# A change to a kernel

A Trainium2 kernel in raw Bass. Each change is traced through the code before it is run; then its result is given, and at the end why.

## The inputs

From the reference program:

~~~python
kernel_name = 'mk_perceiver_d2_seqx_r8_306e96'
~~~

The reference program's inputs, by name, type and shape:

~~~text
x: float32 [64, 32, 256]
ctx_2048: float32 [64, 257, 256]
itok_BxS_0_1023: int32 [64, 32]
mask_Bx1xSxS_fk0: float32 [64, 1, 32, 32]
L0_xattn_Wq: float32 [256, 256]
L0_xattn_Wk: float32 [256, 256]
L0_xattn_Wv: float32 [256, 256]
L0_xattn_Wo: float32 [256, 256]
L0_xattn_gate: float32 [1, 32, 1, 1]
L0_attn_Wq: float32 [256, 256]
L0_attn_bq: float32 [256]
L0_attn_Wk: float32 [256, 256]
L0_attn_bk: float32 [256]
L0_attn_Wv: float32 [256, 256]
L0_attn_bv: float32 [256]
L0_attn_Wo: float32 [256, 256]
L0_attn_bo: float32 [256]
L0_ffn_w1: float32 [1024, 256]
L0_ffn_g1: float32 [256]
L0_ffn_w2: float32 [1024, 256]
L0_ffn_g2: float32 [256]
L0_ffn_w3: float32 [256, 1024]
L0_ffn_g3: float32 [1024]
L1_xattn_W_kvc: float32 [256, 64]
L1_xattn_W_dq: float32 [256, 96]
L1_xattn_W_uq: float32 [96, 2048]
L1_xattn_W_qr: float32 [96, 1024]
L1_xattn_W_uk: float32 [64, 2048]
L1_xattn_W_kr: float32 [64, 64]
L1_xattn_W_uv: float32 [64, 2048]
L1_xattn_W_o: float32 [2048, 256]
L1_attn_Wq: float32 [256, 256]
L1_attn_bq: float32 [256]
L1_attn_Wk: float32 [256, 256]
L1_attn_bk: float32 [256]
L1_attn_Wv: float32 [256, 256]
L1_attn_bv: float32 [256]
L1_attn_Wo: float32 [256, 256]
L1_attn_bo: float32 [256]
L1_attn_truth_gate: float32 [1]
L1_attn_balance_gate: float32 [1]
L1_attn_order_gate: float32 [1]
L1_attn_justice_gate: float32 [1]
L1_attn_harmony_gate: float32 [1]
L1_ffn_router_w: float32 [8, 256]
L1_ffn_gate_w: float32 [8, 512, 256]
L1_ffn_up_w: float32 [8, 512, 256]
L1_ffn_down_w: float32 [8, 256, 512]
~~~

## The kernel

This version passes the check below. Parts that the changes do not touch are left out, as marked.

~~~python
from contextlib import ExitStack
import numpy as np
import concourse.bass as bass
from concourse import mybir
F32 = mybir.dt.float32
BF16 = mybir.dt.bfloat16
I32 = mybir.dt.int32
ALU = mybir.AluOpType
ACT = mybir.ActivationFunctionType
AX = mybir.AxisListType
P = 128
HID = 256
KT = HID // P
B = 64
S = 32
NT = B * S // P
BT = P // S
# ... lines 18 to 25 left out
G0, HA, D0 = 8, 4, 8
# ... lines 27 to 33 left out
    def __init__(self, sem, per, base=0):
        self.sem, self.per, self.base = sem, per, base
    def at(self, turn, count):
        return turn * self.per + (count + self.base)
class Chain:
    def __init__(self, sem, per):
        self.sem, self.per = sem, per
        self.turn, self.n = 0, 0
    def at(self, turn):
        self.turn, self.n = turn, 0
# ... lines 44 to 54 left out
def build(nc, d, out):
    root = ExitStack()
    def signal(name, per=1):
        return Signal(root.enter_context(nc.semaphore(name)), per)
    risen = {}
    def shared(name, per, turns):
        sem, base = risen[name] if name in risen else (root.enter_context(nc.semaphore(name)), 0)
        risen[name] = (sem, base + per * turns)
        return Signal(sem, per, base)
# ... lines 64 to 67 left out
    ps = root.enter_context(nc.psum_tensor("ps", [P, 8, 512], F32))
# ... lines 69 to 113 left out
            def sb(name, shape, dt=F32):
                return mem.enter_context(nc.sbuf_tensor(name, shape, dt))
            phases.append(make(sb))
    def adapter_attention(sb):
# ... lines 118 to 129 left out
        ctail = sb("a_ctail", [P, KT, B * G0])
        xn = sb("a_xn", [P, 2, HID])
        xnT = sb("a_xnT", [P, 2, KT, P])
        q_all = sb("a_q", [P, KT, B * S])
        k_all = sb("a_k", [P, KT, B * S])
        v_self = sb("a_vself", [P, NT, HID])
        v_tail = sb("a_vtail", [P, 4, HID])
        t1 = sb("a_t1", [P, HID])
        t2 = sb("a_t2", [P, HID])
        oT_all = sb("a_oT", [P, KT, B * S])
        cT = [sb(f"a_cT{j}", [P, KT, LC]) for j in range(2)]
        kT = [sb(f"a_kT{j}", [P, KT, LK]) for j in range(2)]
        v = [sb(f"a_v{j}", [P, 2, HID]) for j in range(2)]
        vbd = [sb(f"a_vbd{j}", [P, KT, P]) for j in range(2)]
        vt = [sb(f"a_vt{j}", [G0, HID]) for j in range(2)]
        qbd = [sb(f"a_qbd{j}", [P, KT, HA, S]) for j in range(2)]
        pr = [sb(f"a_pr{j}", [P, G0, LC]) for j in range(2)]
        pT = [sb(f"a_pT{j}", [P, 2, 2, P]) for j in range(2)]
        pTs = sb("a_pTs", [P, KT, P])
        pTt = sb("a_pTt", [G0, P])
        nm = [sb(f"a_nm{j}", [P, G0]) for j in range(2)]
        ssum = [sb(f"a_ssum{j}", [P, 2, G0]) for j in range(2)]
        rr = [sb(f"a_rr{j}", [P, 2, G0]) for j in range(2)]
        ratio = [sb(f"a_ratio{j}", [P, G0]) for j in range(2)]
        sf = [sb(f"a_sf{j}", [P, G0, S]) for j in range(2)]
        sfm = sb("a_sfm", [P, G0])
        ra = [sb(f"a_ra{j}", [P, G0, HA, D0]) for j in range(2)]
        r4 = [sb(f"a_r4{j}", [P, KT, P]) for j in range(2)]
        ow = sb("a_ow", [P, KT, HA, S])
        ot = sb("a_ot", [P, 2, KT, P])
        w_loaded = shared("w_loaded", 16 * 10, 1)
        gate_ready, wvg_ready, vbd_zeroed = signal("a_gate_ready"), signal("a_wvg_ready"), signal("a_vbd_zeroed", 2)
        vt_psum, vt_ready = signal("a_vt_psum"), signal("a_vt_ready")
        xn_ready, xT_psum, xT_ready = shared("xn_ready", 1, NT), shared("xT_psum", 1, NT), shared("xT_ready", 1, NT)
        qk_psum, rope_done = shared("qk_psum", 1, NT), signal("a_rope_done", 2)
# ... lines 165 to 171 stand in the diff
        score_psum, max_ready, self_out = shared("score_psum", 4, B), shared("max_ready", 4, B), signal("a_self_out", 4)
        exp_done, self_sub, self_exp = shared("exp_done", 4, B), shared("both_self_sub_v_psum", 1, B), shared("both_self_exp_v_ready", 1, B)
        sum_link = chain("a_sum_link", 2)
        ratio_ready, scaled, ra_ready = shared("both_ratio_ready_sub_done_r2_done", 1, B), shared("both_scaled_exp_done_z_half", 1, B), shared("both_ra_ready_p_ready_z_ready", 1, B)
        sub_link = chain("a_sub_link", 2)
        t_psum, t_out = shared("t_psum", 4, B), shared("t_out", 4, B)
        st_psum, st_out, r_psum, r_out = shared("both_st_psum_o_ready_kn_out", 1, B), signal("a_st_out"), signal("a_r_psum"), signal("a_r_out")
        pv_psum, st_done, w_done, o_out = (shared("pv_psum", 4, B), signal("a_st_done"), signal("a_w_done"),
                                           shared("o_out", 1, B))
        ot_ready, y_psum = shared("ot_ready", 1, NT), shared("y_psum", 1, NT)
        QK_BANK = ((1, 2), (3, 4))
        VS_BANK, VT_BANK = (5, 6), 5
        Y_BANK = (1, 3)
        S_BANK, T_BANK, P_BANK, O_BANK = (0, 2), (4, 5), 6, 7
        def rows(g):
            return slice(S * (g % HA), S * (g % HA) + S)
        def sp(eng):
            for dst, name in ((wqk, "a_wqk"), (wv, "a_wv"), (wo, "a_wo"), (rope, "a_rope"), (hmask, "a_hmask"),
                              (own, "a_own"), (tmask, "a_tmask"), (gate, "a_gate"), (ctail, "a_ctail"),
                              (amask, "a_amask")):
                eng.dma_start(dst[:], d[name]).then_inc(w_loaded.sem, 16)
            for j in range(2):
                eng.dma_start(cT[j][:, :, :], d["ctx"][j]).then_inc(ctx_loaded[j].sem, 16)
            eng.wait_ge(vbd_zeroed.sem, vbd_zeroed.at(1, 0))
            eng.wait_ge(vt_ready.sem, vt_ready.at(1, 0))
            eng.wait_ge(vs_ready.sem, vs_ready.at(NT, 0))
            for b in range(B):
                j, at = b % 2, S * (b % BT)
                if b >= 2:
                    eng.wait_ge(st_done.sem, st_done.at(b - 1, 0))
                for r in range(HA):
                    own_rows = v_self[at:at + S, b // BT, :].rearrange("p (m r e) -> p m r e", m=KT, r=HA)
                    eng.dma_start(vbd[j][rows(r), :, rows(r)], own_rows[:, :, r, :]).then_inc(vb_loaded[j].sem, 16)
                at = G0 * (b % 16)
                eng.dma_start(vt[j][:, :], v_tail[at:at + G0, b // 16, :]).then_inc(vb_loaded[j].sem, 16)
                if b + 2 < B:
                    eng.wait_ge(v_psum.sem, v_psum.at(b, 1))
                    eng.dma_start(cT[j][:, :, :], d["ctx"][b + 2]).then_inc(ctx_loaded[j].sem, 16)
        def pool(eng):
# ... lines 211 to 227 left out
            def step(b, j):
                copies(b + 1, 1 - j)
                shares(b - 1, 1 - j)
# ... lines 231 to 234 left out
            with eng.Fori(1, B // 2 - 1) as i:
# ... lines 236 to 239 left out
        def scalar(act):
# ... lines 241 to 253 left out
            with act.Fori(0, NT // 2 - 1) as i:
# ... lines 255 to 263 left out
            def values_out(b, j):
                act.wait_ge(v_psum.sem, v_psum.at(b, 1))
                act.activation(v[j][:, :, :], ps[:, P_BANK, :].rearrange("p (c e) -> p c e", c=2), ACT.Copy)\
                    .then_inc(v_out.sem, 1)
# ... lines 268 to 286 left out
            def step(b, j, ahead=True):
                at = b if isinstance(b, int) else 2 * BT
                exps(b, j, 0, at < 2)
                values_out(b, j)
                exps(b, j, 1, at < 2)
                if ahead:
                    keys_out(b + 1, 1 - j, 0, at < 1)
                exps(b, j, 2, at < 2)
                if at > 0:
                    shares_turned(b - 1)
                if ahead:
                    keys_out(b + 1, 1 - j, 1, at < 1)
                exps(b, j, 3, at < 2)
                if at > 0:
                    scales_turned(b - 1, 1 - j, at < 3)
                act.wait_ge(self_sub.sem, self_sub.at(b, 1))
                act.activation(sf[j][:, :, :], sf[j][:, :, :], ACT.Exp).then_inc(self_exp.sem, 1)
# ... lines 304 to 307 left out
            with act.Fori(1, B // 2 - 1) as i:
# ... lines 309 to 320 left out
            with act.Fori(1, NT // 2) as i:
                for j in range(2):
                    stage(i * 2 + j, j)
        def vector(dve):
# ... lines 325 to 329 left out
            with dve.Fori(0, NT) as t:
# ... lines 331 to 359 left out
            with dve.Fori(0, NT // 2 - 1) as i:
# ... lines 361 to 407 left out
            def step(b, j, scores=True):
                at = b if isinstance(b, int) else 2 * BT
                for u in range(4):
                    if scores:
                        score_out(b, j, u, at < 2)
                    if u == 0 and at > 1:
                        combine(b - 2, j)
                    if at > 0:
                        turn_out(b - 1, u, at < 2)
                    if u == 0 and at > 0:
                        sums(b - 1, 1 - j)
                if scores:
                    sub(b, j)
            for b in range(3):
                step(b, b % 2)
            with dve.Fori(1, B // 2 - 1) as i:
# ... lines 424 to 428 left out
            with dve.Fori(0, NT // 2) as i:
# ... lines 430 to 432 left out
        def tensor(pe):
# ... lines 434 to 469 left out
            with pe.Fori(0, NT // 2 - 1) as i:
# ... lines 471 to 476 left out
            def keys(b, j, m, pair):
                if m == 0:
                    pe.wait_ge(ctx_loaded[j].sem, ctx_loaded[j].at(pair + 1, 0))
                    pe.wait_ge(v_out.sem, v_out.at(b, 0))
# ... lines 481 to 486 left out
            def values(b, j):
                pe.wait_ge(k_out.sem, k_out.at(b, 2))
                for c in range(2):
                    for k in range(KT):
                        ins = pe.matmul(ps[:, P_BANK, c * HID:c * HID + HID], lhsT=cT[j][:, k, c * P:c * P + P],
                                        rhs=wvg[:, k, :], start=(k == 0), stop=(k == KT - 1))
                ins.then_inc(v_psum.sem, 1)
# ... lines 494 to 534 left out
            def weigh(b, j, u):
                pe.wait_ge(t_out.sem, t_out.at(b, u + 1))
                if u == 0:
                    pe.wait_ge(v_out.sem, v_out.at(b, 1))
                    pe.wait_ge(w_done.sem, w_done.at(b, 0))
                for c in range(2):
                    for k in range(2):
                        g = 2 * u + k
                        m = g // HA
                        ins = pe.matmul(ps[rows(g), O_BANK, m * P:m * P + P], lhsT=v[j][:, c, g * S:g * S + S],
                                        rhs=pT[u % 2][:, k, c, :], start=(m == 0 and c == 0), stop=(m == 1 and c == 1),
                                        skip_group_check=True)
                ins.then_inc(pv_psum.sem, 1)
            def weigh_shares(b, j, pair):
                pe.wait_ge(st_out.sem, st_out.at(b, 1))
                pe.wait_ge(vb_loaded[j].sem, vb_loaded[j].at(pair + 1, 0))
# ... lines 551 to 556 left out
            def step(b, j, pair, scores=True, ahead=True):
                at = b if isinstance(b, int) else 2 * BT
                for u in range(4):
                    if scores:
                        score(b, j, u, at < 1)
                    if u == 0 and at > 1:
                        weigh(b - 2, j, 3)
                    if u == 0 and scores:
                        values(b, j)
                    if u >= 2 and ahead:
                        keys(b + 1, 1 - j, u - 2, pair)
                    if at > 0:
                        turn(b - 1, 1 - j, u, at < 2)
                        if u > 0:
                            weigh(b - 1, 1 - j, u - 1)
                        if u == 2:
                            turn_shares(b - 1, 1 - j)
                        if u == 3:
                            turn_scales(b - 1, 1 - j)
                            weigh_shares(b - 1, 1 - j, pair - 1)
# ... lines 577 to 581 left out
            with pe.Fori(1, B // 2 - 1) as i:
# ... lines 583 to 586 left out
            weigh(B - 1, 1, 3)
# ... lines 588 to 594 left out
            with pe.Fori(0, NT // 2) as i:
# ... lines 596 to 599 left out
    def self_attention(sb):
# ... lines 601 to 620 left out
        qk_psum, qk_ready, v_psum, v_ready = (shared("qk_psum", 1, NT), shared("qk_ready", 4, NT), shared("both_self_sub_v_psum", 1, NT),
# ... lines 622 to 624 left out
        pT_psum, pT_ready, o_psum, o_ready, y_psum = (shared("pT_psum", 1, NT), shared("pT_ready", 1, NT), shared("o_psum", 1, NT),
# ... lines 626 to 633 left out
        def scalar(act):
            act.wait_ge(w_loaded.sem, w_loaded.at(1, 0))
            norm_scalar(act, n)
            def front(t):
                act.wait_ge(xT_psum.sem, xT_psum.at(t, 1))
                act.wait_ge(v_psum.sem, v_psum.at(t, 0))
# ... lines 640 to 646 left out
            def values_out(t):
                act.wait_ge(v_psum.sem, v_psum.at(t, 1))
                act.wait_ge(o_psum.sem, o_psum.at(t, 0))
                act.activation(v[:, :], ps[:, 2, 0:HID], ACT.Copy).then_inc(v_ready.sem, 1)
            def back(t, more=True):
                act.wait_ge(sub_done.sem, sub_done.at(t, 1))
                act.activation(sc[:, :, :], sc[:, :, :], ACT.Exp).then_inc(exp_done.sem, 1)
                if more:
# ... lines 655 to 658 left out
                act.wait_ge(o_psum.sem, o_psum.at(t, 1))
                act.activation(oT[:, :, :], ps[:, 6, 0:HID].rearrange("p (k c) -> p k c", k=KT), ACT.Copy)\
                    .then_inc(o_ready.sem, 1)
                if more:
# ... lines 663 to 665 left out
            with act.Fori(0, NT - 1) as t:
                back(t)
            back(NT - 1, False)
        def vector(dve):
# ... lines 670 to 700 left out
            with dve.Fori(1, NT - 1) as t:
# ... lines 702 to 707 left out
        def tensor(pe):
            pe.wait_ge(w_loaded.sem, w_loaded.at(1, 0))
            def front(t):
# ... lines 711 to 722 left out
                pe.wait_ge(v_ready.sem, v_ready.at(t, 0))
                for k in range(KT):
                    pe.matmul(ps[:, 2, 0:HID], lhsT=xnT[:, k, :], rhs=wv[:, k, :], start=(k == 0), stop=False)
                pe.matmul(ps[:, 2, 0:HID], lhsT=ones[0:1, :], rhs=bvo[0:1, 0, :], start=False, stop=True)\
                    .then_inc(v_psum.sem, 1)
# ... lines 728 to 734 left out
            def back(t):
# ... lines 736 to 740 left out
                pe.wait_ge(v_ready.sem, v_ready.at(t, 1))
# ... lines 742 to 745 left out
                ins.then_inc(o_psum.sem, 1)
# ... lines 747 to 753 left out
            with pe.Fori(0, NT - 1) as t:
# ... lines 755 to 759 left out
    def ternary_ffn(sb):
# ... lines 761 to 805 left out
        def pool(eng):
# ... lines 807 to 809 left out
            with eng.Fori(0, NT) as t:
# ... lines 811 to 814 left out
        def scalar(act):
# ... lines 816 to 829 left out
            def back(t, more=True):
# ... lines 831 to 836 left out
                if more:
# ... lines 838 to 843 left out
            with act.Fori(0, NT - 1) as t:
# ... lines 845 to 848 left out
        def vector(dve):
# ... lines 850 to 923 left out
            with dve.Fori(1, NT - 1) as t:
# ... lines 925 to 932 left out
        def tensor(pe):
# ... lines 934 to 966 left out
            with pe.Fori(0, NT - 1) as t:
# ... lines 968 to 972 left out
    def latent_attention(sb):
# ... lines 974 to 1023 left out
        v_psum, v_out = shared("v_psum", 1, B), shared("v_out", 1, B)
# ... lines 1025 to 1033 left out
        TURN_BANK, Y_BANK = (0, 2), (4, 5)
        S_BANK, T_BANK, O_BANK, P_BANK = (0, 2), (4, 5), 6, 7
# ... lines 1036 to 1040 left out
        def sp(eng):
# ... lines 1042 to 1049 left out
            with eng.Fori(1, B // 2) as i:
                for j in range(2):
                    eng.wait_ge(v_psum.sem, v_psum.at(i * 2 + (j - 1), 0))
                    eng.dma_start(cT[j][:, :, :], d["ctx"][i * 2 + j]).then_inc(ctx_loaded[j].sem, 16)
        AHEAD = BT + 1
        def steps(eng, step):
            for b in range(BT):
                step(b, b, 0, (b + 1) // 2)
            with eng.Fori(0, (B - 4 * BT) // (2 * BT)) as i:
# ... lines 1059 to 1062 left out
        def pool(eng):
# ... lines 1064 to 1071 left out
            def step(b, s, tile, pair):
                if not (isinstance(b, int) and b == B - 1):
                    key_sum(b + 1, (s + 1) % 2)
                if not (isinstance(b, int) and b >= B - AHEAD):
                    query_sum(b + AHEAD, (s + AHEAD) // BT % 2, (s + 1) % BT)
# ... lines 1077 to 1080 left out
        def scalar(act):
# ... lines 1082 to 1098 left out
            with act.Fori(0, NT // 2 - 1) as i:
# ... lines 1100 to 1114 left out
            def step(b, s, tile, pair):
                j, first = s % 2, isinstance(b, int) and b < 2
                for u in range(2):
                    act.wait_ge(max_ready.sem, max_ready.at(b, u + 1))
                    if u == 0 and not first:
                        act.wait_ge(t_psum.sem, t_psum.at(b - 1, 0))
                    for k in range(2):
                        g = 2 * u + k
                        ins = act.activation(pr[j][:, g, :], st[u][:, k, :], ACT.Exp, bias=nm[u][:, k:k + 1],
                                             accum_out=sm[j][:, g:g + 1])
                    ins.then_inc(exp_done.sem, 1)
                    if not (isinstance(b, int) and b == 0):
                        turn_out(b - 1, u, first)
                if not (isinstance(b, int) and b == B - 1):
                    distances(b + 1, 1 - j, isinstance(b, int) and b == 0)
# ... lines 1130 to 1146 left out
            with act.Fori(0, NT // 2 - 1) as i:
# ... lines 1148 to 1152 left out
        def vector(dve):
# ... lines 1154 to 1158 left out
            with dve.Fori(0, NT // 2) as i:
# ... lines 1160 to 1181 left out
            def values_out(b, j, first):
                dve.wait_ge(v_psum.sem, v_psum.at(b, 1))
# ... lines 1184 to 1186 left out
                dve.tensor_tensor(v3[j][:, :, :], spread(ps[0:G1, T_BANK[1], 2 * P:2 * P + KVC], 1, G1),
                                  spread(own3[:, :], 2, KVC), ALU.mult).then_inc(v_out.sem, 1)
# ... lines 1189 to 1220 left out
            def step(b, s, tile, pair):
                j, n = s % 2, b if isinstance(b, int) else BT
                window(b, j, n == 0)
                scores_out(b, 0, n == 0)
                if n > 0:
                    recip(b - 1, 1 - j)
                if n > 1:
                    combine(b - 2, j)
                values_out(b, j, n < 2)
                if n < B - 1:
                    keys_out(b + 1, 1 - j, n == 0)
                scores_out(b, 1, n == 0)
                if n > 0:
                    last_out(b - 1, n == 1)
                if n < B - AHEAD:
                    if n >= BT - 1:
                        dve.wait_ge(score_psum.sem, score_psum.at(b + 1 - (s + 1) % BT, 0))
                    queries_out(b + AHEAD, (s + AHEAD) // BT % 2, (s + 1) % BT, False)
# ... lines 1239 to 1246 left out
            with dve.Fori(0, NT // 2) as i:
# ... lines 1248 to 1250 left out
        def tensor(pe):
# ... lines 1252 to 1281 left out
            with pe.Fori(0, NT // 2 - 1) as i:
# ... lines 1283 to 1287 left out
            def keys(b, j, pair, first=False):
                pe.wait_ge(ctx_loaded[j].sem, ctx_loaded[j].at(pair + 1, 0))
# ... lines 1290 to 1306 left out
            def values(b, j, first):
                if not first:
                    pe.wait_ge(t3_out.sem, t3_out.at(b - 1, 0))
                for c in range(2):
                    for k in range(KT):
                        pe.matmul(ps[:, T_BANK[1], P + c * KVC:P + c * KVC + KVC], lhsT=cT[j][:, k, c * P:c * P + P],
                                  rhs=kw[:, k, 0:KVC], start=(k == 0), stop=(k == KT - 1))
                for k in range(KT):
                    ins = pe.matmul(ps[0:G1, T_BANK[1], 2 * P:2 * P + KVC], lhsT=cT[j][:, k, LAST:LC].to_broadcast([P, G1]),
                                    rhs=kw[:, k, 0:KVC], start=(k == 0), stop=(k == KT - 1))
                ins.then_inc(v_psum.sem, 1)
# ... lines 1318 to 1325 left out
            def turn_last(b, j, values):
                pe.wait_ge(v_out.sem, v_out.at(values, 1))
# ... lines 1328 to 1340 left out
            def weigh(b, j, u):
                if u == 0:
                    pe.wait_ge(t3_out.sem, t3_out.at(b, 1))
                    pe.wait_ge(v_out.sem, v_out.at(b, 1))
                    pe.wait_ge(o_out.sem, o_out.at(b, 0))
                    pe.matmul(ps[:, O_BANK, 0:HID], lhsT=pT3[:, :], rhs=v3[j][:, :, :].rearrange("p g c -> p (g c)"),
                              start=True, stop=False)
                pe.wait_ge(t_out.sem, t_out.at(b, u + 1))
                for k in range(2):
                    g = 2 * u + k
                    dst = ps[:, O_BANK, g * KVC:g * KVC + KVC]
                    pe.matmul(dst, lhsT=pT[u][:, k, 0, :], rhs=vc[j][:, 0, :], start=False, stop=False)
                    ins = pe.matmul(dst, lhsT=pT[u][:, k, 1, :], rhs=vc[j][:, 1, :], start=False,
                                    stop=(g == G1 - 1))
                ins.then_inc(pv_psum.sem, 1)
            def step(b, s, tile, pair):
                j, n = s % 2, b if isinstance(b, int) else BT
                score(b, j, 0, s, n == 0)
                if n > 1:
                    weigh(b - 2, j, 1)
                values(b, j, n == 0)
                if n > 0:
                    turn(b - 1, 1 - j, 0)
                if n < B - 1:
                    keys(b + 1, 1 - j, pair)
                score(b, j, 1, s, n == 0)
                if n > 0:
                    turn_last(b - 1, 1 - j, b)
                if n < B - AHEAD:
                    queries(b + AHEAD, (s + 1) % BT, tile + (2 if s % BT == BT - 1 else 1), b + 1)
                if n > 0:
                    turn(b - 1, 1 - j, 1)
                    weigh(b - 1, 1 - j, 0)
# ... lines 1374 to 1377 left out
            weigh(B - 2, 0, 1)
            turn(B - 1, 1, 0)
            turn_last(B - 1, 1, B - 1)
            weigh(B - 1, 1, 0)
            turn(B - 1, 1, 1)
            weigh(B - 1, 1, 1)
# ... lines 1384 to 1401 left out
                ins.then_inc(y_psum.sem, 1)
            for j in range(2):
                turn_o(j, j, first=True)
            project(0, 0, first=True)
            with pe.Fori(0, NT // 2 - 1) as i:
                for j in range(2):
                    turn_o(i * 2 + (j + 2), j)
                    project(i * 2 + (j + 1), 1 - j)
            project(NT - 1, 1)
        return dict(sp=sp, pool=pool, scalar=scalar, vector=vector, tensor=tensor)
    phase(latent_attention)
    def gated_attention(sb):
        n = 4
        D = 16
        NH = NH1
        DV = D + 1
        wqk = sb("e_wqk", [P, 2, KT, HID])
        wv = sb("e_wv", [P, KT, HID])
        wo = sb("e_wo", [P, KT, HID])
        bqk = sb("e_bqk", [P, 2 * KT])
        bvT = sb("e_bvT", [P, KT, P])
        bo = sb("e_bo", [1, HID])
        head = sb("e_head", [P, BT])
        odd = sb("e_odd", [P, 2])
        bonus = sb("e_bonus", [P, S])
        gates = sb("e_gates", [P, 5])
        sg = sb("e_sg", [P, 5])
        gc = sb("e_gc", [P, 5])
        gs = sb("e_gs", [P, 1])
        ob = sb("e_ob", [P, S])
        bq = sb("e_bq", [P, KT])
        bk = sb("e_bk", [P, KT, 2])
        yb = sb("e_yb", [P, HID])
        xn = sb("e_xn", [P, HID])
        xnT = sb("e_xnT", [P, KT, P])
# ... lines 1437 to 1444 stand in the diff
        u = sb("e_u", [P, NH, S])
        dif = sb("e_dif", [P, NH, S - 1])
        tt = sb("e_tt", [P, NH, S])
        f = sb("e_f", [P, NH, S])
        pr = sb("e_pr", [P, NH, S])
        pT = sb("e_pT", [P, HA, P])
        ow = sb("e_ow", [P, HID])
        oT = sb("e_oT", [P, KT, P])
        rc = sb("e_rc", [P, 12, NH])
        kn2 = sb("e_kn2", [P, NH])
        kn = sb("e_kn", [P, NH])
        half = sb("e_half", [P, NH])
# ... lines 1457 to 1468 stand in the diff
        t_done, exp_in, exp_done = (shared("both_up_psum_t_done", 1, NT), shared("both_sil_done_exp_in", 2, NT),
                                    shared("both_h_ready_exp_done", 2, NT))
        dif_done, u_done = shared("both_ms_done_dif_done", 1, NT), shared("both_hs_in_u_done", 1, NT)
        kn_ready, z_half, z_ready = (shared("both_hs_done_kn_ready", 1, NT), shared("both_scaled_exp_done_z_half", 1, NT),
                                     shared("both_ra_ready_p_ready_z_ready", 1, NT))
        ln_in, ln_done = shared("both_nh_ready_ln_in", 1, NT), shared("both_nhT_psum_ln_done", 1, NT)
        pT_psum, pT_ready, o_psum = shared("pT_psum", 1, NT), shared("pT_ready", 1, NT), shared("o_psum", 1, NT)
        r2_done, o_ready = shared("both_ratio_ready_sub_done_r2_done", 1, NT), shared("o_out", 1, NT)
        oT_psum, oT_ready, y_psum = shared("oT_psum", 1, NT), shared("oT_ready", 1, NT), shared("y_psum", 1, NT)
        xb_done = shared("both_h3_ready_xb_done", 1, NT)
        (MAX, MEAN, SE, SU, RSE, LSE, AD, TMAX, T1, T2, CON, LOW) = range(12)
        S_BANK, X_BANK, QK_BANK, V_BANK, PT_BANK, O_BANK, Y_BANK = 0, 2, 3, 4, 5, 6, 7
        KN_AT = HID
        def tokens(b):
            return slice(S * b, S * b + S)
        def sp(eng):
            for dst, name in ((wqk, "e_wqk"), (wv, "e_wv"), (wo, "e_wo"), (bqk, "e_bqk"), (bvT, "e_bvT"), (bo, "e_bo"),
                              (head, "e_head"), (odd, "e_odd"), (bonus, "e_bonus"), (gates, "e_gates")):
                eng.dma_start(dst[:], d[name]).then_inc(w_loaded.sem, 16)
# ... lines 1488 to 1502 stand in the diff
            eng.wait_ge(yb_ready.sem, yb_ready.at(0, 1))
            def keys(t):
                eng.wait_ge(qk_ready.sem, qk_ready.at(t, 3 * KT))
                eng.wait_ge(kn_psum.sem, kn_psum.at(t, 0))
                eng.tensor_tensor(kk[:, :, :, :], kx[:, :, :, :], kx[:, :, :, :], ALU.mult).then_inc(kk_ready.sem, 1)
            def step(t, more):
                eng.wait_ge(kn_out.sem, kn_out.at(t, 1))
                eng.tensor_tensor(kn[:, :], kn2[:, :], half[:, :], ALU.pow).then_inc(kn_ready.sem, 1)
                if more:
                    keys(t + 1)
                eng.tensor_tensor(x_all[:, t, :], x_all[:, t, :], yb[:, :], ALU.add).then_inc(xb_done.sem, 1)
            keys(0)
            with eng.Fori(0, NT - 1) as t:
                step(t, True)
            step(NT - 1, False)
        def scalar(act):
            act.wait_ge(w_loaded.sem, w_loaded.at(1, 0))
            act.activation(sg[:, :], gates[:, :], ACT.Sigmoid).then_inc(sig_done.sem, 1)
            norm_scalar(act, n)
            act.wait_ge(bias_ready.sem, bias_ready.at(1, 0))
            act.wait_ge(zeroed.sem, zeroed.at(1, 0))
            def turned(t):
                act.wait_ge(xT_psum.sem, xT_psum.at(t, 1))
                act.activation(xnT[:, :, :], ps[:, X_BANK, 0:HID].rearrange("p (k c) -> p k c", k=KT), ACT.Copy)\
                    .then_inc(xT_ready.sem, 1)
            def queries_keys(t):
                act.wait_ge(qk_psum.sem, qk_psum.at(t, 1))
                for m in range(KT):
                    act.activation(q[:, m, :], ps[:, QK_BANK, m * P:m * P + P], ACT.Identity, bias=bq[:, m:m + 1],
                                   scale=1.0 / np.sqrt(D)).then_inc(qk_ready.sem, 1)
                for m in range(KT):
# ... lines 1534 to 1544 stand in the diff
                if not first:
                    act.wait_ge(dif_done.sem, dif_done.at(t, 0))
                    act.wait_ge(t_done.sem, t_done.at(t, 0))
                act.activation(sc[:, :, :].rearrange("p (j n) k -> p j (n k)", j=2), ps[:, S_BANK:S_BANK + 2, 0:HID], ACT.Copy).then_inc(sc_ready.sem, 1)
                act.wait_ge(kn_psum.sem, kn_psum.at(t, 1))
                if not first:
                    act.wait_ge(kn_ready.sem, kn_ready.at(t, 0))
                act.activation(kn2[:, :], ps[:, V_BANK, KN_AT:KN_AT + NH], ACT.Copy).then_inc(kn_out.sem, 1)
            def shares(t):
                act.wait_ge(pT_psum.sem, pT_psum.at(t, 1))
                act.activation(pT[:, :, :], ps[:, PT_BANK, :].rearrange("p (g q) -> p g q", g=HA), ACT.Copy)\
                    .then_inc(pT_ready.sem, 1)
            def outputs(t):
# ... lines 1558 to 1564 stand in the diff
                    shares(t - 1)
                act.wait_ge(exp_in.sem, exp_in.at(t, 1))
# ... lines 1567 to 1573 stand in the diff
                    outputs(t - 1)
                act.wait_ge(exp_in.sem, exp_in.at(t, 2))
                act.activation(pr[:, :, :], f[:, :, :], ACT.Exp).then_inc(exp_done.sem, 1)
                if more:
# ... lines 1578 to 1589 stand in the diff
            dve.wait_ge(w_loaded.sem, w_loaded.at(1, 0))
            dve.tensor_scalar(bq[:, :], bqk[:, 0:KT], 1.0 / np.sqrt(D), None, ALU.mult).then_inc(bias_ready.sem, 1)
            dve.tensor_tensor(bk[:, :, :], spread(bqk[:, KT:], 2, 2), spread(odd[:, :], 1, KT), ALU.mult)\
                .then_inc(bias_ready.sem, 1)
            norm_vector(dve, n)
            dve.wait_ge(sig_done.sem, sig_done.at(0, 1))
            def normal(t, first=False):
                if not first:
                    dve.wait_ge(xT_psum.sem, xT_psum.at(t, 0))
                normed(dve, xn[:, :], t).then_inc(xn_ready.sem, 1)
            normal(0, True)
            normal(1)
            for k, c in enumerate((-0.01, 0.1 / float(np.log(S)), 1.0, 0.1, -0.1 / (S - 1))):
                ins = dve.tensor_scalar(gc[:, k:k + 1], sg[:, k:k + 1], c, None, ALU.mult)
            glink.link(dve, ins)
            glink.link(dve, dve.tensor_scalar(ob[:, :], bonus[:, :], gc[:, 2:3], None, ALU.mult))
            glink.link(dve, dve.tensor_scalar(gs[:, :], gc[:, 3:4], -1.0, 1.0, ALU.mult, ALU.add))
            glink.end()
            dve.wait_ge(yb_psum.sem, yb_psum.at(0, 1))
            dve.tensor_copy(yb[:, :], ps[:, Y_BANK, 0:HID]).then_inc(yb_ready.sem, 1)
            def scaled(t):
                dve.wait_ge(o_psum.sem, o_psum.at(t, 1))
                o = ps[:, O_BANK, 0:NH * DV].rearrange("p (n e) -> p n e", e=DV)
                dve.reciprocal(r2[:, :], o[:, :, D]).then_inc(r2_done.sem, 1)
                dve.wait_ge(r2_done.sem, r2_done.at(t, 1))
                dve.tensor_tensor(ow[:, :].rearrange("p (n e) -> p n e", e=D), o[:, :, 0:D], spread(r2[:, :], 2, D),
                                  ALU.mult).then_inc(o_ready.sem, 1)
            def added(t):
                dve.wait_ge(y_psum.sem, y_psum.at(t, 1))
                dve.wait_ge(xb_done.sem, xb_done.at(t, 1))
                add_to_x(dve, n, t, ps[:, Y_BANK, 0:HID])
            def step(t, prev=True, more=True, more2=True):
                link.at(t)
                dve.wait_ge(sc_ready.sem, sc_ready.at(t, 1))
                link.link(dve, dve.tensor_reduce(rc[:, MAX, :], sc[:, :, :], AX.X, ALU.max))
                if prev:
# ... lines 1626 to 1633 left out
                if prev:
# ... lines 1635 to 1663 left out
                if prev:
                    added(t - 1)
            step(0, prev=False)
            with dve.Fori(1, NT - 2) as t:
                step(t)
            step(NT - 2, more2=False)
            step(NT - 1, more=False, more2=False)
            scaled(NT - 1)
            added(NT - 1)
        def tensor(pe):
# ... lines 1674 to 1689 left out
                            ins = pe.matmul(ps[:, QK_BANK, at:at + P], lhsT=wqk[:, w, k, m * P:m * P + P],
                                            rhs=xnT[:, k, :], start=(k == 0), stop=(k == KT - 1))
                ins.then_inc(qk_psum.sem, 1)
            def project_v(t, first=False):
                pe.wait_ge(qk_ready.sem, qk_ready.at(t, 3 * KT))
                if not first:
                    pe.wait_ge(sc_ready.sem, sc_ready.at(t, 0))
                    pe.wait_ge(kn_out.sem, kn_out.at(t, 0))
                for k in range(KT):
                    ins = pe.matmul(ps[:, V_BANK, 0:HID], lhsT=xnT[:, k, :], rhs=wv[:, k, :],
                                    start=(k == 0), stop=(k == KT - 1))
                ins.then_inc(v_psum.sem, 1)
            def score(t, half):
                for i in range(BT):
                    for b in range(BT):
                        r = 2 * ((b + i) % 2) + half
                        m = i // 2
                        at = (half * KT + m) * 2 * S
                        ins = pe.matmul(ps[tokens(b), S_BANK + r // 2, at:at + 2 * S], lhsT=q[tokens(r), m, tokens(b)],
                                        rhs=kx[tokens(r), m, :, tokens(b)], start=True, stop=True)
                ins.then_inc(s_psum.sem, 1)
                if half == 0:
                    pe.wait_ge(s_psum.sem, s_psum.at(t, 1))
            def norms(t):
                pe.wait_ge(kk_ready.sem, kk_ready.at(t, 1))
                pe.wait_ge(v_ready.sem, v_ready.at(t, 1))
                for m in range(KT):
                    for o in range(2):
                        at = m * 2 + o
                        ins = pe.matmul(ps[:, V_BANK, KN_AT + at:KN_AT + NH:HA], lhsT=kk[:, m, o, :],
                                        rhs=head[:, :], start=True, stop=True)
                ins.then_inc(kn_psum.sem, 1)
            def turn_p(t):
                pe.wait_ge(exp_done.sem, exp_done.at(t, 2))
                for g in range(HA):
# ... lines 1725 to 1738 stand in the diff
                layer_wait(pe, n + 1, t)
                for k in range(KT):
                    ins = pe.transpose(ps[:, Y_BANK, HID + k * P:HID + k * P + P], ow[:, k * P:k * P + P], ident[:, :])
                ins.then_inc(oT_psum.sem, 1)
            def output(t):
                pe.wait_ge(oT_ready.sem, oT_ready.at(t, 1))
                for k in range(KT):
# ... lines 1746 to 1759 stand in the diff
                if prev:
                    turn_o(t - 1)
                if more:
                    norms(t + 1)
                    score(t + 1, 1)
                if prev:
                    output(t - 1)
            turn_x(0)
            project(0)
            project_v(0, True)
            score(0, 0)
# ... lines 1771 to 1782 stand in the diff
    phase(gated_attention)
    def experts(sb):
        n = 5
        IK = IE // P
        NW = 3 * NE
        WE = KT * IE
        wf = sb("f_wf", [P, 8, WE])
        wt = sb("f_wt", [P, NW, WE], BF16)
        neg = sb("f_neg", [P, 2, WE])
        negd = sb("f_negd", [P, WE])
        wr = sb("f_wr", [P, KT, NE])
        asum = sb("f_asum", [P, NW])
        ws = sb("f_ws", [P, 4, NW])
        ec = sb("f_ec", [P, 2, NE])
        xn = sb("f_xn", [P, HID])
        xnT = sb("f_xnT", [P, KT, P])
        lg = sb("f_lg", [P, 6, NE])
        ls = sb("f_ls", [P, 8])
        cmp_ = sb("f_cmp", [P, 2, NE, NE])
        lower = sb("f_lower", [P, NE, NE])
        cmb = [sb(f"f_cmb{j}", [P, NE]) for j in range(2)]
        nxf = sb("f_nxf", [P, HID])
        nx = sb("f_nx", [P, HID], BF16)
        nxT = [sb(f"f_nxT{j}", [P, KT, P], BF16) for j in range(2)]
        xs = sb("f_xs", [P, 4])
        kf = [sb(f"f_kf{j}", [P, NE]) for j in range(2)]
        rg = [sb(f"f_rg{j}", [P, IE]) for j in range(2)]
        rg2 = [sb(f"f_rg2{j}", [P, IE]) for j in range(2)]
        act_ = [sb(f"f_act{j}", [P, IE]) for j in range(2)]
        ams = [sb(f"f_ams{j}", [P, 6]) for j in range(4)]
        magic = sb("f_magic", [P, 1])
        nh = [sb(f"f_nh{j}", [P, IE], BF16) for j in range(2)]
        nhT = [sb(f"f_nhT{j}", [P, IK, P], BF16) for j in range(2)]
        wr_loaded = signal("f_wr_loaded", 32)
# ... lines 1817 to 1834 left out
        def tiles(eng, parts, step):
# ... lines 1836 to 1838 left out
            with eng.Fori(0, NT // 2 - 1) as i:
# ... lines 1840 to 1849 left out
        def pool(eng):
# ... lines 1851 to 1857 left out
            with eng.Fori(0, NT) as t:
# ... lines 1859 to 1864 left out
        def scalar(act):
# ... lines 1866 to 1883 left out
            def step(t, s, more, first=False):
                for e in range(NE if more else NE + LAG):
                    if e < NE:
                        j = e % 2
                        act.wait_ge(up_psum.sem, up_psum.at(t, e + 1))
                        if not (first and e < 2):
                            act.wait_ge(sq_done.sem, sq_done.at(t, e - 1))
                        act.activation(rg[j][:, :], ps[:, 2 + 2 * j, :], ACT.Relu).then_inc(rg_done.sem, 1)
                    k = e - 2
                    if k < NE and not (first and k < 0):
                        act.wait_ge(hT_psum.sem, hT_psum.at(t, k + 1))
                        if not (first and k < 2):
                            act.wait_ge(y_psum.sem, y_psum.at(t, k - 1))
                        act.activation(nhT[k % 2][:, :, :], ps16[:, 6, 0:512].rearrange("p (k c) -> p k c", k=IK),
                                       ACT.Copy).then_inc(hT_ready.sem, 1)
                    k = e - 1
                    if k < NE and not (first and k < 0):
                        act.wait_ge(size_done.sem, size_done.at(t, k + 1))
                        act.activation(act_[k % 2][:, :], act_[k % 2][:, :], ACT.Identity, bias=magic[:, 0:1],
                                       scale=ams[k % 4][:, 3:4]).then_inc(q_done.sem, 1)
                    if 2 <= e <= 4 and more:
                        parts[e - 2](t + 1, 1 - s)
# ... lines 1906 to 1910 left out
        def vector(dve):
# ... lines 1912 to 1976 left out
            def step(t, s, more, first=False):
# ... lines 1978 to 1997 left out
                for e in range(NE if more else NE + LAG):
# ... lines 1999 to 2022 left out
                    if e in (1, 4, 5) and more:
                        parts[(1, 4, 5).index(e)](t + 1, 1 - s)
                elink.end()
                if not more:
# ... lines 2027 to 2031 left out
        def tensor(pe):
# ... lines 2033 to 2056 left out
            def step(t, s, more, first=False):
                pe.wait_ge(nxT_ready.sem, nxT_ready.at(t, 1))
                for e in range(NE if more else NE + LAG):
# ... lines 2060 to 2086 left out
                    if 2 <= e <= 3 and more:
# ... lines 2088 to 2190 left out
    at = np.arange(HID).reshape(KT, BT, 2, 16)
# ... lines 2192 to 2218 left out
~~~

## The check

Each version is built for the chip and then run in the instruction-level simulator with its race detector on. The run must end, and the outputs must be finite and agree with the reference within bounds. A version can fail by a data race, a semaphore race, a deadlock, NaN or inf, wrong values, a read of memory that it has not written, or a refusal by the build. The simulator fills memory that was never written with NaN and refuses most reads of bytes that still belong to an earlier tile.

## Change 1, to the kernel above

~~~diff
--- before.py
+++ after.py
@@ -165,7 +165,7 @@
         vs_psum, vs_ready = signal("a_vs_psum"), signal("a_vs_ready")
         rope_link = chain("a_rope_link", 4)
         ctx_loaded = [shared(f"ctx_loaded{j}", 16, B // 2) for j in range(2)]
-        vb_loaded = [signal(f"a_vb_loaded{j}", 16 * 5) for j in range(2)]
+        vb_loaded = [shared(f"vb_loaded{j}", 16 * 5, B // 2) for j in range(2)]
         self_copied = signal("a_self_copied", 2)
         k_psum, k_out = shared("k_psum", 2, B), signal("a_k_out", 2)
         v_psum, v_out = shared("v_psum", 1, B), shared("v_out", 1, B)
@@ -1437,8 +1437,8 @@
         q = sb("e_q", [P, KT, P])
         kx = sb("e_kx", [P, KT, 2, P])
         kk = sb("e_kk", [P, KT, 2, P])
-        vs = sb("e_vs", [P, BT, HA, DV])
-        vb = sb("e_vb", [P, BT, HA, HA * DV])
+        vs = [sb(f"e_vs{j}", [P, BT, HA, DV]) for j in range(2)]
+        vb = [sb(f"e_vb{j}", [P, BT, HA, HA * DV]) for j in range(2)]
         sc = sb("e_sc", [P, NH, S])
         w1 = sb("e_w1", [P, NH, S])
         w2 = sb("e_w2", [P, NH, S])
@@ -1457,12 +1457,12 @@
         z = sb("e_z", [P, 2, NH])
         r2 = sb("e_r2", [P, NH])
         w_loaded = shared("w_loaded", 16 * 10, 1)
-        sig_done, zeroed, bias_ready = signal("e_sig_done"), signal("e_zeroed", 3), signal("e_bias_ready", 2)
+        sig_done, zeroed, bias_ready = signal("e_sig_done"), signal("e_zeroed", 5), signal("e_bias_ready", 2)
         yb_psum, yb_ready = signal("e_yb_psum"), signal("e_yb_ready")
         glink, link = chain("e_glink", 3), chain("e_link", 12)
         xn_ready, xT_psum, xT_ready = shared("xn_ready", 1, NT), shared("xT_psum", 1, NT), shared("xT_ready", 1, NT)
         qk_psum, qk_ready = shared("qk_psum", 1, NT), shared("qk_ready", 3 * KT, NT)
-        v_psum, v_ready, vb_loaded = shared("v_psum", 1, NT), shared("v_out", 1, NT), signal("e_vb_loaded", 16 * 4 * BT)
+        v_psum, v_ready, vb_loaded = shared("v_psum", 1, NT), shared("v_out", 1, NT), [shared(f"vb_loaded{j}", 16 * 4 * BT, NT // 2) for j in range(2)]
         kk_ready = shared("both_nx_ready_kk_ready", 1, NT)
         kn_out = shared("both_st_psum_o_ready_kn_out", 1, NT)
         s_psum, kn_psum, sc_ready = shared("s_psum", 2, NT), shared("k_psum", 1, NT), shared("both_nhT_ready_sc_ready", 1, NT)
@@ -1488,15 +1488,16 @@
             eng.wait_ge(zeroed.sem, zeroed.at(1, 0))
             for t in range(NT):
                 eng.wait_ge(v_ready.sem, v_ready.at(t, 1))
-                if t:
-                    eng.wait_ge(o_psum.sem, o_psum.at(t, 0))
+                if t > 1:
+                    eng.wait_ge(o_psum.sem, o_psum.at(t - 1, 0))
                 for h in range(HA):
                     for b in range(BT):
-                        eng.dma_start(vb[tokens(h), b, h, :], vs[tokens(b), h, :, :].rearrange("p g e -> p (g e)"))\
-                            .then_inc(vb_loaded.sem, 16)
+                        eng.dma_start(vb[t % 2][tokens(h), b, h, :],
+                                      vs[t % 2][tokens(b), h, :, :].rearrange("p g e -> p (g e)")).then_inc(vb_loaded[t % 2].sem, 16)
         def pool(eng):
-            eng.memset(vb[:, :, :, :], 0.0).then_inc(zeroed.sem, 1)
-            eng.memset(vs[:, :, :, :], 1.0).then_inc(zeroed.sem, 1)
+            for j in range(2):
+                eng.memset(vs[j][:, :, :, :], 1.0).then_inc(zeroed.sem, 1)
+                eng.memset(vb[j][:, :, :, :], 0.0).then_inc(zeroed.sem, 1)
             eng.wait_ge(w_loaded.sem, w_loaded.at(1, 0))
             eng.memset(half[:, :], 0.5).then_inc(zeroed.sem, 1)
             eng.wait_ge(zeroed.sem, zeroed.at(1, 0))
@@ -1534,11 +1535,11 @@
                     for o in range(2):
                         act.activation(kx[:, m, o, :], ps[:, QK_BANK, HID + m * P:HID + m * P + P], ACT.Identity,
                                        bias=bk[:, m, o:o + 1], scale=odd[:, o:o + 1]).then_inc(qk_ready.sem, 1)
-            def values(t, first=False):
+            def values(t, j, pair=0):
                 act.wait_ge(v_psum.sem, v_psum.at(t, 1))
-                if not first:
-                    act.wait_ge(vb_loaded.sem, vb_loaded.at(t, 0))
-                act.activation(vs[:, :, :, 0:D], ps[:, V_BANK, 0:HID].rearrange("p (h g e) -> p h g e", h=BT, g=HA),
+                if pair is not None:
+                    act.wait_ge(vb_loaded[j].sem, vb_loaded[j].at(pair, 0))
+                act.activation(vs[j][:, :, :, 0:D], ps[:, V_BANK, 0:HID].rearrange("p (h g e) -> p h g e", h=BT, g=HA),
                                ACT.Copy).then_inc(v_ready.sem, 1)
             def scores(t, first=False):
                 act.wait_ge(s_psum.sem, s_psum.at(t, 2))
@@ -1558,7 +1559,7 @@
                 act.wait_ge(oT_psum.sem, oT_psum.at(t, 1))
                 act.activation(oT[:, :, :], ps[:, Y_BANK, HID:2 * HID].rearrange("p (k c) -> p k c", k=KT), ACT.Copy)\
                     .then_inc(oT_ready.sem, 1)
-            def step(t, prev=True, more=True):
+            def step(t, j, pair, prev=True, more=True):
                 if more:
                     turned(t + 1)
                 if prev:
@@ -1567,7 +1568,7 @@
                 act.activation(w2[:, :, :], w1[:, :, :], ACT.Exp).then_inc(exp_done.sem, 1)
                 if more:
                     queries_keys(t + 1)
-                    values(t + 1)
+                    values(t + 1, 1 - j, pair)
                 act.wait_ge(ln_in.sem, ln_in.at(t, 1))
                 act.activation(rc[:, LSE, :], rc[:, SE, :], ACT.Ln).then_inc(ln_done.sem, 1)
                 if prev:
@@ -1578,12 +1579,13 @@
                     scores(t + 1)
             turned(0)
             queries_keys(0)
-            values(0, True)
+            values(0, 0, None)
             scores(0, True)
-            step(0, prev=False)
-            with act.Fori(1, NT - 1) as t:
-                step(t)
-            step(NT - 1, more=False)
+            step(0, 0, None, prev=False)
+            with act.Fori(0, NT // 2 - 1) as i:
+                step(i * 2 + 1, 1, i + 1)
+                step(i * 2 + 2, 0, i + 1)
+            step(NT - 1, 1, NT // 2, more=False)
             shares(NT - 1)
             outputs(NT - 1)
         def vector(dve):
@@ -1725,14 +1727,14 @@
                     ins = pe.transpose(ps[:, PT_BANK, g * P:g * P + P],
                                        pr[:, g * HA:g * HA + HA, :].rearrange("p h k -> p (h k)"), ident[:, :])
                 ins.then_inc(pT_psum.sem, 1)
-            def weigh(t):
+            def weigh(t, j, pair):
                 pe.wait_ge(pT_ready.sem, pT_ready.at(t, 1))
-                pe.wait_ge(vb_loaded.sem, vb_loaded.at(t + 1, 0))
+                pe.wait_ge(vb_loaded[j].sem, vb_loaded[j].at(pair, 0))
                 W = HA * DV
                 for g in range(HA):
                     for b in range(BT):
                         ins = pe.matmul(ps[tokens(b), O_BANK, g * W:g * W + W], lhsT=pT[:, g, tokens(b)],
-                                        rhs=vb[:, b, :, g * DV:g * DV + DV], start=True, stop=True)
+                                        rhs=vb[j][:, b, :, g * DV:g * DV + DV], start=True, stop=True)
                 ins.then_inc(o_psum.sem, 1)
             def turn_o(t):
                 pe.wait_ge(o_ready.sem, o_ready.at(t, 1))
@@ -1746,14 +1748,14 @@
                     ins = pe.matmul(ps[:, Y_BANK, 0:HID], lhsT=oT[:, k, :], rhs=wo[:, k, :], start=(k == 0),
                                     stop=(k == KT - 1))
                 ins.then_inc(y_psum.sem, 1)
-            def step(t, prev=True, more=True):
+            def step(t, j, pair, prev=True, more=True):
                 if prev:
                     turn_p(t - 1)
                 if more:
                     turn_x(t + 1)
                     project(t + 1)
                 if prev:
-                    weigh(t - 1)
+                    weigh(t - 1, 1 - j, pair)
                 if more:
                     project_v(t + 1)
                     score(t + 1, 0)
@@ -1771,12 +1773,13 @@
             norms(0)
             score(0, 1)
             pe.wait_ge(yb_ready.sem, yb_ready.at(0, 1))
-            step(0, prev=False)
-            with pe.Fori(1, NT - 1) as t:
-                step(t)
-            step(NT - 1, more=False)
+            step(0, 0, None, prev=False)
+            with pe.Fori(0, NT // 2 - 1) as i:
+                step(i * 2 + 1, 1, i + 1)
+                step(i * 2 + 2, 0, i + 1)
+            step(NT - 1, 1, NT // 2, more=False)
             turn_p(NT - 1)
-            weigh(NT - 1)
+            weigh(NT - 1, 1, NT // 2)
             turn_o(NT - 1)
             output(NT - 1)
         return dict(sp=sp, pool=pool, scalar=scalar, vector=vector, tensor=tensor)
~~~

### Trace

1. Hunks in order.
- Adapter phase: `vb_loaded` changes from private signals to `shared(f"vb_loaded{j}", 16 * 5, B // 2)`.
- `vs` and `vb` become lists of two.
- `zeroed` goes to 5 per turn, and the gated `vb_loaded` becomes two shared signals of 256 per turn, 8 turns each.
- sp: fills alternate slots, and the `o_psum` wait moves from `at(t, 0)` to `at(t - 1, 0)` for `t > 1`.
- pool: four memsets replace two.
- scalar: `values` takes `j` and `pair`, and its step loop is unrolled by two.
- tensor: `weigh` takes `j` and `pair`, and its step loop is unrolled by two.

2. NT = 64*32/128 = 16, BT = 4, HA = 4, NH is 16 (`o` uses NH*DV with D = 16), DV = 17. One `vs` takes 4*4*17*4 = 1088 bytes per partition and one `vb` takes 4*4*68*4 = 4352. Growth is 5440 bytes. The printed gated tensors are mostly of a few KiB or less. The complete SBUF total cannot be formed from the printed lines, but nothing printed puts this phase near the partition's capacity.

3. Is the base of the shared semaphore right? In the adapter each `b` makes four own-row DMAs and one tail DMA on `vb_loaded[j]`, so 80 per tile. 32 tiles per slot give 2560. `shared` records `base + per * turns` = 80*32 = 2560, so the gated signal starts at 2560. A gated tile makes 4*4 DMAs of 16 = 256, which equals `16 * 4 * BT`. The counts match, and `at(pair, 0)` is 2560 + 256*pair. No other printed phase takes these names, and the semaphore total falls by one.

4. Can a gated increment reach an adapter wait that is still pending? The adapter's PE waits in `weigh_shares` at `at(pair + 1, 0)`. In the gated phase sp issues its first fill only after `v_ready.at(0, 1)`. That needs ACT `values(0)`, which needs `v_psum` from PE's gated `project_v(0)`, later in PE's stream than every adapter wait. Could adapter DMAs still be outstanding? The last waits on each slot at 2560 cover them all. The call for tile B-1 is left out, but the adapter's pair arguments are unchanged, and `per` is still 80 with base 0.

5. Initialisation. pool increments `zeroed` for vs0, vb0, vs1, vb1 and `half`: five, as declared. sp waits `zeroed.at(1, 0)` = 5 before any fill, and ACT waits 5 before `values(0)`. So the ones column of both `vs` slots and the zero blocks of both `vb` slots exist first. The memsets may touch bytes of an earlier phase. sp's weight loads also start at once in the new phase, and the phase boundary that governs both is in left-out lines which the change does not alter.

6. ACT `values` by hand. `values(0, 0, None)` writes vs0 with no wait. `step(0, 0, None)` calls `values(1, 1, None)`, which writes vs1, also unused so far. Loop i = 0: `step(1, 1, 1)` calls `values(2, 0, 1)` and waits slot 0 at 2816, which is fill 0 done. `step(2, 0, 1)` calls `values(3, 1, 1)`, which waits for fill 1. Middle, i = 3: `values(8, 0, 4)` needs fills 0, 2, 4, 6, which are four; `values(9, 1, 4)` needs 1, 3, 5, 7. Last, i = 6: `values(14, 0, 7)` and `values(15, 1, 7)`. Then `step(15, 1, 8, more=False)` writes none. The loop covers 1 to 14. Each wait follows the last DMA reading that slot.

7. sp by hand. Fill 0 and fill 1 need only `v_ready` at 1 and 2 past base. Fill 2 waits `o_psum.at(1, 0)`, meaning `weigh(0)` has finished reading vb0. Fill 8 waits for 7 weighs, 0 to 6, so `weigh(6)` has released vb0. Fill 15 waits for `weigh(13)`, which frees vb1. The slot rewritten is always that of t-2. Skipping the wait at t = 1 is right, since vb1 has no reader yet.

8. PE `weigh`. `step(1, 1, 1)` does `weigh(0, 0, 1)`: slot 0 at 2816. `step(2, 0, 1)` does `weigh(1, 1, 1)`. i = 6: `weigh(12, 0, 7)` with even fills 0 to 12, seven; `weigh(13, 1, 7)`. `step(15, 1, 8)` does `weigh(14, 0, 8)`, and the tail does `weigh(15, 1, 8)`. All are exact, with the slot matching `t % 2`.

9. Could two fills mix on one semaphore? The Trainium skill's DMA page warns that two in-flight DMA groups on one semaphore let partial counts satisfy an earlier wait. Fill t+2 follows `weigh(t)`, which itself waited for the full count of fill t. Adjacent fills use different semaphores. ACT's wait for fill t in `values(t+2)` precedes `v_ready` of t+2, hence precedes fill t+2. Every wait threshold is therefore met only by its own group.

10. What ordering did the old `vb_loaded` wait in `values` carry incidentally? It implied that `weigh(t-2)` was done before `values(t)`. Users of that implication would be `pT`, `V_BANK` and `O_BANK`.
- `pT`: `shares(t)` waits `pT_psum.at(t, 1)` from `turn_p(t)`, issued by PE after `weigh(t-1)`. The skill's TensorE page says matmuls start and complete in program order, so that signal covers the reads.
- `V_BANK`: `norms(t)` waits `v_ready.at(t, 1)`, and `project_v(t+1)` waits `kn_out` and `sc_ready`; `norms(t)` precedes it on PE.
- `O_BANK`: `weigh(t)` overwrites what DVE `scaled(t-1)` reads. PE runs `turn_o(t-1)` in `step(t)`, waiting `o_ready.at(t - 1, 1)`, before `weigh(t)` in `step(t+1)`.
None leans on the removed wait.

11. `kx` and `pr`: `queries_keys(t+1)` follows `qk_psum`, and PE already waited `kk_ready` in `norms(t)`. `pr` is rewritten after `outputs(t-1)`, whose `oT_psum` comes after `turn_p(t-1)`. These hold independently of `vb_loaded`.

12. Deadlock? Fill t needs `values(t)` (ACT step t-1) and `weigh(t-2)` (PE step t-1). That weigh precedes `project_v(t)` on PE and needs fill t-2 and `shares(t-2)`, which ACT runs earlier in the same step t-1. `values(t)` needs `project_v(t)` and fill t-2. All dependencies point to earlier work, so no cycle forms.

13. sp's `v_ready` wait may now be passed late, with `values(t+1)` already counted. Only ACT increments it in this phase, one engine in FIFO order, so a threshold still certifies tile t. The same holds for PE and `o_psum`.

14. Operands: list indices are Python integers, and the turns `i + 1` and tiles `i * 2 + 1` are affine expressions of the kind used in the other loops. AP shapes are unchanged.

15. No fault was found. The riskiest new access is fill t overwriting `vb[t % 2]` one tile sooner. It is closed by `eng.wait_ge(o_psum.sem, o_psum.at(t - 1, 0))`, with `act.wait_ge(vb_loaded[j].sem, vb_loaded[j].at(pair, 0))` guarding `vs`. The forecast is a pass, the remaining doubt lying in the left-out phase boundary.

Verdict before the run: it passes the check (chance of passing: 88 in 100).

### Result

The version passed the check. It also gave the right result on a Trainium2 chip.

## Why change 1 passed

A near version failed with a semaphore race:

~~~text
SemaphoreRace: PE (I-9822) waits for semaphore $216 e_vb_loaded >= 256, which can be met by SP (I-645) (incremented it to 16), SP (I-646) (incremented it to 32), SP (I-647) (incremented it to 48), SP (I-648) (incremented it to 64), SP (I-649) (incremented it to 80), SP (I-650) (incremented it to 96), SP (I-651) (incremented it to 112), SP (I-652) (incremented it to 128), SP (I-653) (incremented it to 144), SP (I-654) (incremented it to 160), SP (I-655) (incremented it to 176), SP (I-656) (incremented it to 192), SP (I-657) (incremented it to 208), SP (I-658) (incremented it to 224), SP (I-659) (incremented it to 240), SP (I-660) (incremented it to 256) and also by SP (I-657) (incremented it  [cut]
~~~

From that version to this one (the hunks that bear on the fault; 7 others are left out):

~~~diff
--- before.py
+++ after.py
@@ -1463,5 +1463,5 @@
         xn_ready, xT_psum, xT_ready = shared("xn_ready", 1, NT), shared("xT_psum", 1, NT), shared("xT_ready", 1, NT)
         qk_psum, qk_ready = shared("qk_psum", 1, NT), shared("qk_ready", 3 * KT, NT)
-        v_psum, v_ready, vb_loaded = shared("v_psum", 1, NT), shared("v_out", 1, NT), signal("e_vb_loaded", 16 * 4 * BT)
+        v_psum, v_ready, vb_loaded = shared("v_psum", 1, NT), shared("v_out", 1, NT), [shared(f"vb_loaded{j}", 16 * 4 * BT, NT // 2) for j in range(2)]
         kk_ready = shared("both_nx_ready_kk_ready", 1, NT)
         kn_out = shared("both_st_psum_o_ready_kn_out", 1, NT)
@@ -1494,5 +1494,5 @@
                     for b in range(BT):
                         eng.dma_start(vb[t % 2][tokens(h), b, h, :],
-                                      vs[t % 2][tokens(b), h, :, :].rearrange("p g e -> p (g e)")).then_inc(vb_loaded.sem, 16)
+                                      vs[t % 2][tokens(b), h, :, :].rearrange("p g e -> p (g e)")).then_inc(vb_loaded[t % 2].sem, 16)
         def pool(eng):
             for j in range(2):
@@ -1536,8 +1536,8 @@
                         act.activation(kx[:, m, o, :], ps[:, QK_BANK, HID + m * P:HID + m * P + P], ACT.Identity,
                                        bias=bk[:, m, o:o + 1], scale=odd[:, o:o + 1]).then_inc(qk_ready.sem, 1)
-            def values(t, j, first=False):
+            def values(t, j, pair=0):
                 act.wait_ge(v_psum.sem, v_psum.at(t, 1))
-                if not first:
-                    act.wait_ge(vb_loaded.sem, vb_loaded.at(t - 1, 0))
+                if pair is not None:
+                    act.wait_ge(vb_loaded[j].sem, vb_loaded[j].at(pair, 0))
                 act.activation(vs[j][:, :, :, 0:D], ps[:, V_BANK, 0:HID].rearrange("p (h g e) -> p h g e", h=BT, g=HA),
                                ACT.Copy).then_inc(v_ready.sem, 1)
@@ -1728,7 +1728,7 @@
                                        pr[:, g * HA:g * HA + HA, :].rearrange("p h k -> p (h k)"), ident[:, :])
                 ins.then_inc(pT_psum.sem, 1)
-            def weigh(t, j):
+            def weigh(t, j, pair):
                 pe.wait_ge(pT_ready.sem, pT_ready.at(t, 1))
-                pe.wait_ge(vb_loaded.sem, vb_loaded.at(t + 1, 0))
+                pe.wait_ge(vb_loaded[j].sem, vb_loaded[j].at(pair, 0))
                 W = HA * DV
                 for g in range(HA):
~~~

The change lets fill t start while fill t-1 may still be landing, because sp now waits `o_psum.at(t - 1, 0)`. The easiest place to break is therefore the count on `vb_loaded`. The near version kept one `e_vb_loaded` for both slots. Its message says PE's wait for >= 256 can be met by the sixteen DMAs I-645 to I-660, and also by another set beginning with I-657, the rest cut. Likely that set includes DMAs of fill 1, whose 16-steps can make up 256 before fill 0 has all landed. The Trainium skill's DMA page states the rule: with two DMAs in flight on one semaphore, a wait can pass early, so use one semaphore per in-flight slot.

`.then_inc(vb_loaded[t % 2].sem, 16)` applies it. Fills 0 and 1 count on different semaphores. Fill 2 returns to slot 0 only after `weigh(0)`, which itself waited for slot 0's full turn, `vb_loaded[j].at(pair, 0)` with pair 1. ACT's `values(t + 1, 1 - j, pair)` waits on the same per-slot turn before rewriting `vs`. The shared names begin at 16*5*32 = 2560, the adapter's final count, and each gated fill adds 16*4*4 = 256.

The trace in hindsight. The forecast was right. Step 9 decided it: adjacent fills use different semaphores, and each threshold is met only by its own group, which is the distinction between this version and the near one. Steps 6 to 8 count the turns correctly: `values(14, 0, 7)` needs seven even fills, and fill 15 waits for `weigh(13)`. Steps 2, 4 and 5 rested partly on left-out lines: the SBUF total, the last adapter calls and the phase boundary. The pass settles these for the simulator, and the reported chip run gave the right result. Step 15 named the earlier `vb` overwrite as riskiest; the near version failed instead at the count on `vb_loaded`, a point that step 9 had already closed.

To carry over. When a second buffer lets two groups of DMAs be in flight, check that each slot has its own semaphore and that a slot's next group starts only after a wait for its previous full count.
